# A change to a kernel

A Trainium2 kernel in raw Bass. Each change is traced through the code before it is run; then its result is given, and at the end why.

## The inputs

The reference program's inputs, by name, type and shape:

~~~text
x: float32 [2, 1024, 256]
ctx_768: float32 [2, 77, 192]
L0_attn_W_in: float32 [2064, 256]
L0_attn_b_in: float32 [2064]
L0_attn_in_ln_w: float32 [256]
L0_attn_in_ln_b: float32 [256]
L0_attn_W_out: float32 [256, 512]
L0_attn_out_ln_w: float32 [256]
L0_attn_out_ln_b: float32 [256]
L0_attn_smear_factor: float32 [16]
L0_attn_log_scale: float32 [16]
L0_xattn_Wq: float32 [256, 1024]
L0_xattn_Wk: float32 [192, 1024]
L0_xattn_Wv: float32 [192, 1024]
L0_xattn_Wout: float32 [1024, 256]
L0_xattn_bout: float32 [256]
L0_ffn_gate_w: bfloat16 [32, 256]
L0_ffn_bias: float32 [32]
L0_ffn_W1: bfloat16 [32, 256, 128]
L0_ffn_W3: bfloat16 [32, 256, 128]
L0_ffn_W2: bfloat16 [32, 128, 256]
L0_ffn_sw1: bfloat16 [128, 256]
L0_ffn_sw3: bfloat16 [128, 256]
L0_ffn_sw2: bfloat16 [256, 128]
L1_attn_Wq: float32 [256, 1024]
L1_attn_Wk: float32 [256, 256]
L1_attn_Wv: float32 [256, 256]
L1_attn_Wo: float32 [1024, 256]
L1_xattn_Wq: float32 [256, 256]
L1_xattn_bq: float32 [256]
L1_xattn_Wkv: float32 [512, 192]
L1_xattn_bkv: float32 [512]
L1_xattn_Wo: float32 [256, 256]
L1_xattn_bo: float32 [256]
L1_ffn_Ws1: float32 [256, 128]
L1_ffn_Ws2: float32 [128, 256]
L1_ffn_W1: float32 [8, 256, 128]
L1_ffn_W2: float32 [8, 128, 256]
L1_ffn_Wr: float32 [256, 8]
L2_attn_Wq: float32 [256, 256]
L2_attn_Wk: float32 [256, 256]
L2_attn_Wv: float32 [256, 256]
L2_attn_Wo: float32 [256, 256]
L2_xattn_Wq: float32 [256, 256]
L2_xattn_Wk: float32 [256, 192]
L2_xattn_Wv: float32 [256, 192]
L2_xattn_Wo: float32 [256, 256]
L2_xattn_bo: float32 [256]
L2_ffn_prototypes: float32 [32, 256]
L2_ffn_B: float32 [32, 16, 256]
L2_ffn_A: float32 [32, 256, 16]
L2_ffn_bias: float32 [32, 256]
L2_ffn_temp: float32 []
L3_attn_W_dq: float32 [128, 256]
L3_attn_W_uq: float32 [256, 128]
L3_attn_W_dkv: float32 [128, 256]
L3_attn_W_uk: float32 [256, 128]
L3_attn_W_uv: float32 [256, 128]
L3_attn_W_o: float32 [256, 256]
L3_xattn_g_x: float32 [256]
L3_xattn_b_x: float32 [256]
L3_xattn_g_c: float32 [192]
L3_xattn_b_c: float32 [192]
L3_xattn_Wq: float32 [256, 1024]
L3_xattn_Wk: float32 [192, 1024]
L3_xattn_Wv: float32 [192, 1024]
L3_xattn_Wo: float32 [1024, 256]
L3_ffn_ln_scale: float32 [256]
L3_ffn_ln_bias: float32 [256]
L3_ffn_attn_w: float32 [256, 256]
L3_ffn_attn_b: float32 [256]
L3_ffn_gate_w: float32 [8, 256]
L3_ffn_w1: float32 [8, 256, 1024]
L3_ffn_b1: float32 [8, 1024]
L3_ffn_w2: float32 [8, 1024, 256]
L3_ffn_b2: float32 [8, 256]
L3_ffn_next_w: float32 [256, 256]
L3_ffn_next_b: float32 [256]
~~~

## The kernel

This version passes the check below. Parts that the changes do not touch are left out, as marked.

~~~python
from contextlib import ExitStack, contextmanager
import concourse.bass as bass
from concourse import mybir
F32 = mybir.dt.float32
U32 = mybir.dt.uint32
BF16 = mybir.dt.bfloat16
ALU = mybir.AluOpType
ACT = mybir.ActivationFunctionType
AX = mybir.AxisListType
P = 128
D = 256
DC = D // P
B, T = 2, 1024
N = B * T
NT = N // P
TB = T // P
M = 77
CTX = 192
EPS = 1e-5
GT = 4
GN = GT * P
NG = N // GN
# ... lines 23 to 36 left out
class Count:
    def __init__(self, eng, sem, n, turn):
        self.eng, self.sem, self.n, self.turn, self.at = eng, sem, n, turn, 0
# ... lines 40 to 49 left out
class Phase:
    def __init__(self, k, name):
        self.k, self.name, self.ctx, self.sems, self.s = k, name, ExitStack(), [], {}
    def sb(self, name, shape, dt=F32):
        return self.ctx.enter_context(self.k.nc.sbuf_tensor(f"{self.name}_{name}", shape, dt))
# ... lines 55 to 67 left out
def weight_rows(w, kc=None):
    return w.rearrange("(c p) n -> p c n", p=P)
class Tail:
    def __init__(self, ph, x_in, bias=None, pre=None):
        self.ph, self.x_in, self.bias, self.pre = ph, x_in, bias, pre
# ... lines 73 to 86 left out
        ph.sems_of("y_ready xin_ld r_done chain ve_ready sd_ready xn_ready xn_turned xts_ready")
        self.norms = 2 if pre else 1
        self.n_chain = (self.norms - 1) * (3 * GT + 3) + (bias is not None) + 2 * GT + 1
    def load(self, sp, g):
        ph = self.ph
# ... lines 92 to 94 left out
        sp.dma_start(self.xin[:], self.x_in[ds(g * GN, GN), :].rearrange("(t p) d -> p t d", p=P)).then_inc(ph.s["xin_ld"], 16)
    def _norm(self, dve, ch, g, n, src, dst, done=None):
        ph = self.ph
# ... lines 98 to 115 left out
        else:
            ins.then_inc(done, 1)
    def vector(self, dve, g):
        ph = self.ph
        ch = Count(dve, ph.s["chain"], self.n_chain, g)
        rows = ph.k.xr[:, g * GT:(g + 1) * GT, :]
# ... lines 122 to 132 left out
        if self.x_in is not None:
            dve.wait_ge(ph.s["xin_ld"], 16 * g + 16)
        r, xin = self.r[:], rows if self.x_in is None else self.xin[:]
# ... lines 136 to 144 left out
    def scalar(self, act, g):
        ph = self.ph
        for n in range(self.norms):
            act.wait_ge(ph.s["ve_ready"], self.norms * g + n + 1)
            act.activation(self.sd[:], self.ve[:], ACT.Sqrt).then_inc(ph.s["sd_ready"], 1)
        act.wait_ge(ph.s["xn_turned"], g + 1)
        act.activation(ph.k.xtr[:, :, g * GN:(g + 1) * GN], self.tp, ACT.Copy).then_inc(ph.s["xts_ready"], 1)
    def tensor(self, pe, g):
        ph = self.ph
        pe.wait_ge(ph.s["xn_ready"], g + 1)
        after(pe, ph.s["xts_ready"], g)
        for c in range(DC):
# ... lines 157 to 163 stand in the diff
    xc = ph.sb("n_xc", [P, NG, GT, D])
    wb = ph.sb("n_wb", [P, 2, DC])
    stats, mv = ph.sb("n_stats", [P, NG, GT, 6]), ph.sb("n_mv", [P, NG, GT, 2])
    ve, sd, rs = (ph.sb(n, [P, NG, GT]) for n in ("n_ve", "n_sd", "n_rs"))
    ph.sems_of("n_wb_ld n_chain n_ve_ready n_sd_ready n_xc_ready n_turned n_upper n_ready n_lower")
    xin_ld = [ph.sem(f"n_xin_ld{g}") for g in range(NG)] if x_in is not None else None
    @block.sync
    def _(sp):
        for g in range(NG) if x_in is not None else ():
            sp.dma_start(xin[:, g, :, :], x_in[g * GN:(g + 1) * GN, :].rearrange("(t p) d -> p t d", p=P)).then_inc(xin_ld[g], 16)
        sp.dma_start(wb[:, 0, :], w_col).then_inc(ph.s["n_wb_ld"], 16)
        sp.dma_start(wb[:, 1, :], b_col).then_inc(ph.s["n_wb_ld"], 16)
    @block.vector
    def _(dve):
        ch = Count(dve, ph.s["n_chain"], 0, 0)
        def moments(g):
            if x_in is not None:
# ... lines 181 to 193 left out
                ins = dve.tensor_scalar(xc[:, g, t, :], xin[:, g, t, :], mv[:, g, t, 0:1], rs[:, g, t:t + 1], ALU.subtract, ALU.mult)
            ins.then_inc(ph.s["n_xc_ready"], 1)
        def lower(g):
            t = slice(g * GN, (g + 1) * GN)
            dve.wait_ge(ph.s["n_upper"], g + 1)
            dve.tensor_tensor(parts[1][:, :, t], xnt[:, :, t], parts[0][:, :, t], ALU.subtract).then_inc(ph.s["n_lower"], 1)
        moments(0)
        for g in range(NG):
# ... lines 202 to 207 stand in the diff
            lower(g)
    @block.scalar
    def _(act):
        act.wait_ge(ph.s["n_wb_ld"], 32)
        def columns(g):
            act.wait_ge(ph.s["n_turned"], g + 1)
            for c in range(DC):
                ins = act.activation(xnt[:, c, g * GN:(g + 1) * GN], TP[g % NB][:, c, :], ACT.Identity, scale=wb[:, 0, c:c + 1], bias=wb[:, 1, c:c + 1])
            ins.then_inc(ph.s["n_ready"], 1)
            if parts:
                act.wait_ge(ph.s["n_ready"], g + 1)
                act.activation(parts[0][:, :, g * GN:(g + 1) * GN], xnt[:, :, g * GN:(g + 1) * GN], ACT.Copy).then_inc(ph.s["n_upper"], 1)
        for g in range(NG):
            act.wait_ge(ph.s["n_ve_ready"], g + 1)
# ... lines 222 to 227 stand in the diff
        for g in range(NG):
            pe.wait_ge(ph.s["n_xc_ready"], g + 1)
            if g >= NB:
                pe.wait_ge(ph.s["n_ready"], g - NB + 1)
            for c in range(DC):
# ... lines 233 to 238 stand in the diff
        self.turns, self.values, self.group, self.first, self.last = turns, values, group, first, last
def causal_units(dh):
    per = min(TB, 512 // dh)
    units = []
    for b in range(B):
        for i in range(TB):
            w = (i + 1) * P
# ... lines 246 to 248 left out
            units.append(Unit([b * TB + i], scores, i * P, [(0, w)], [(0, 0, w)], turns,
                              [[(j * P, b * TB + j) for j in range(i + 1)]], n // per, n % per == 0, n % per == per - 1))
            units[-1].slot, units[-1].per = n % per, per
    return units
def cross_units(dh, keys, n_blocks):
    units = []
    step = P if n_blocks == 1 else 2 * P
    for u in range(NT // GT):
# ... lines 257 to 263 left out
        units[-1].slot, units[-1].per = 0, GT
        units[-1].step = step
    return units
def attention(k, name, units, heads, dk, dh, qt, kt, v_all, o_all, kv_of=1, n_keys=N, key_rows=P):
    nc = k.nc
    cross = units[0].mask_at is None
    HB = min(2, heads)
# ... lines 271 to 276 left out
    before = [sum(len(u.turns) for u in units[:i]) for i in range(U + 1)]
    G = before[-1]
    OG = units[-1].group + 1
    per = units[0].per
    with Phase(k, name) as ph:
# ... lines 282 to 290 left out
        ph.sems_of("passed scores max_done exps turned moved values normed recips")
        q_ld, k_ld = [ph.sem(f"q_ld{p}") for p in range(HB)], [ph.sem(f"k_ld{p}") for p in range(HB)]
        v_ready = [ph.sem(f"v_ready{p}") for p in range(HB)]
        S = [k.ps[:, 0:2, :].rearrange("p b c -> p (b c)"), k.ps[:, 2:4, :].rearrange("p b c -> p (b c)")]
        TP = [k.ps[:, 4, :], k.ps[:, 5, :]]
        O = [k.ps[:, 6, :], k.ps[:, 7, :]]
        steps = [(p, u) for p in range(HB) for u in range(U)]
        W = HB * U
        def groups_before(n):
            return (n // U) * G + before[n % U]
        with nc.Block() as block:
            @block.sync
            def _(sp):
                with times(sp, turns) as t:
                    base = t * W
                    for p in range(HB):
# ... lines 307 to 313 left out
                        sp.dma_start(qs[:, p, :, :], src_q).then_inc(q_ld[p], 16)
                        sp.dma_start(ks[:, p, :, :], src_k).then_inc(k_ld[p], 16)
            @block.gpsimd
            def _(pool):
                if not small:
                    return
                with times(pool, turns) as t:
                    for p in range(HB):
                        kh = t * HB + p if kv_of == 1 else (t * HB) // kv_of
                        pool.wait_ge(ph.s["values"], t * W + (p + 1) * U)
                        pool.sem_inc(ph.s["passed"], 1)
                        pool.tensor_copy(vs[:, p, :, :], v_all[0:key_rows, :, ds(kh * dh, dh)]).then_inc(v_ready[p], 1)
            @block.tensor
            def _(pe):
                pe.sem_inc(ph.s["values"], W)
                with times(pe, turns) as t:
                    base = t * W
                    def scores(n):
                        p, i = steps[n]
                        u = units[i]
                        if i == 0:
                            pe.wait_ge(q_ld[p], 16 * t + 16)
                            pe.wait_ge(k_ld[p], 16 * t + 16)
# ... lines 337 to 397 left out
            def _(dve):
                dve.sem_inc(ph.s["moved"], 2)
                dve.sem_inc(ph.s["normed"], 2)
                with times(dve, turns) as t:
# ... lines 402 to 423 left out
                    def norm(n):
# ... lines 425 to 447 left out
class Stack:
    def __init__(self, dh, q_parts, k_parts, rows, max_rows, m0, m_row, m_chunk, q_fill=1.0):
        self.dh, self.q_parts, self.k_parts, self.rows, self.max_rows = dh, q_parts, k_parts, rows, max_rows
        self.m0, self.m_row, self.m_chunk, self.q_fill = m0, m_row, m_chunk, q_fill
# ... lines 452 to 458 left out
class Step:
    def __init__(self, turn, batch, q0, heads, firsts, merge, units):
        self.turn, self.batch, self.q0, self.heads = turn, batch, q0, heads
        self.firsts, self.merge, self.units = firsts, merge, units
class First:
    def __init__(self, p, tile, n, step, key, w, chunk, masked):
        self.p, self.tile, self.n, self.step, self.key, self.w, self.chunk, self.masked = p, tile, n, step, key, w, chunk, masked
class Second:
    def __init__(self, key, vb, off, masked, first, last):
        self.key, self.vb, self.off, self.masked, self.first, self.last = key, vb, off, masked, first, last
class Plan:
    def __init__(self, steps, key_rows, n_keys, lead, invert_at, spread_at):
        self.steps, self.key_rows, self.n_keys = steps, key_rows, n_keys
        self.lead, self.invert_at, self.spread_at = lead, invert_at, spread_at
        self.units = [(s, u) for s, st in enumerate(steps) for u in st.units]
        self.first_unit = [sum(len(st.units) for st in steps[:s]) for s in range(len(steps) + 1)]
        self.merges = [sum(st.merge for st in steps[:s]) for s in range(len(steps) + 1)]
# ... lines 476 to 478 left out
    def lay(self, PR, C, ones):
# ... lines 480 to 484 left out
        before = [add(it) for s in range(self.lead) for it in self.maxima(s)]
        for s, st in enumerate(self.steps):
# ... lines 487 to 492 left out
            parts = []
# ... lines 494 to 498 left out
            total, done, spent, all_cost = sum(p[2] for p in parts), 0, 0, sum(cost)
# ... lines 500 to 508 left out
def causal_plan(H, G, spread_at=2):
# ... lines 510 to 528 left out
class FirstSlot:
    def __init__(self, k, name, keep, plan, G, stack, q, kk, kv_of=1, q_pos=None, k_pos=None, side=None):
        self.plan, self.G, self.stack, self.q, self.kk, self.kv_of, self.q_pos, self.k_pos = plan, G, stack, q, kk, kv_of, q_pos, k_pos
        C, self.GB, self.KH = len(stack.rows), T // QC, G if kv_of == 1 else 1
        where = {"side": side} if side else {}
        self.qs = keep.enter_context(k.nc.sbuf_tensor(f"{name}_qs0", [P, C, self.GB, G, QC], F16, **where))
        self.ks = keep.enter_context(k.nc.sbuf_tensor(f"{name}_ks0", [P, self.KH, C, plan.n_keys], F16, **where))
        self.s = {n: k.nc.alloc_semaphore(f"{name}_first_{n}") for n in ("filled", "loading", "loaded")}
        self.sems = list(self.s.values())
# ... lines 538 to 547 left out
        for c, r0, part in self.stack.q_parts:
# ... lines 549 to 554 left out
        for c, r0, part in self.stack.k_parts:
# ... lines 556 to 563 left out
def packed_attention(k, name, plan, G, stack, q, kk, v_all, o_t, kv_of=1, q_pos=None, k_pos=None, gate=None, split=False, scratch=None, first=None):
# ... lines 565 to 579 left out
    SR = P // 4
    SLOTS = 5 if split else 4 if pairs else 3
    LAG = 2 if split else 0
    FULL = 3
    def by_dve(n):
        return False
    def lows(n):
        return sum(not by_dve(m) for m in range(n + 1)), sum(by_dve(m) for m in range(n + 1))
# ... lines 588 to 594 left out
    items, before, beside, rest = plan.lay(PR, C, not own_sums)
# ... lines 596 to 607 left out
    with Phase(k, name) as ph:
# ... lines 609 to 643 left out
        with nc.Block() as block:
# ... lines 645 to 761 left out
            def _(pe):
# ... lines 763 to 850 left out
                def totals(n):
# ... lines 852 to 854 left out
                    if split:
                        if u.first and s:
                            pe.wait_ge(s_["evac"], EV * s)
                        for half, p_part in enumerate((ph_hi, ph_lo)):
                            for p in range(G):
                                r0 = (half * G + p) * SR
# ... lines 861 to 1020 left out
def project_columns(k, name, o_t, FC, wo, x_in, bias=None, pre=None):
# ... lines 1022 to 1033 left out
            def _(sp):
                sp.dma_start(w[:], weight_rows(wo)).then_inc(ph.s["w_ld"], 16)
                tail.load(sp, 0)
                if bias is not None:
                    sp.dma_start(tail_bias[:], bias).then_inc(ph.s["w_ld"], 16)
                if pre:
                    sp.dma_start(own[0][:], pre[0]).then_inc(ph.s["w_ld"], 16)
                    sp.dma_start(own[1][:], pre[1]).then_inc(ph.s["w_ld"], 16)
                for g in range(1, NG):
                    tail.load(sp, g)
# ... lines 1044 to 1057 left out
            def _(act):
                for g in range(NG):
                    tail.scalar(act, g)
            @block.vector
            def _(dve):
                dve.wait_ge(ph.s["w_ld"], n_ld)
                for g in range(NG):
                    tail.vector(dve, g)
def turn_out(k, name, o_t, dh, MR, x_in):
    nc = k.nc
    FC = o_t.shape[1]
# ... lines 1069 to 1076 left out
            def _(sp):
                for g in range(NG):
                    tail.load(sp, g)
# ... lines 1080 to 1092 left out
            def _(act):
                for g in range(NG):
                    tail.scalar(act, g)
            @block.vector
            def _(dve):
                for g in range(NG):
                    tail.vector(dve, g)
def project_out(k, name, o_all, F, wo, x_in, bias=None, pre=None, gate=None):
    nc = k.nc
    FC = F // P
# ... lines 1103 to 1111 left out
        TP = [k.ps[:, 0, :], k.ps[:, 1, :]]
# ... lines 1113 to 1132 left out
            def _(pool):
                for g in range(NG) if gate is not None else ():
                        after(pool, ph.s["o_turned"], max(g - 1, 0) * FC)
                        tiles = slice(g * GT, (g + 1) * GT)
                        pool.tensor_tensor(gated[:, g % 2, :, :], o_all[:, tiles, :], gate[:, tiles, :], ALU.mult).then_inc(ph.s["o_ready"], 1)
# ... lines 1138 to 1162 left out
            def _(act):
                for g in range(NG):
                    if wo is not None:
                        after(act, ph.s["y_ready"], max(g - 1, 0))
                        for c in range(FC):
                            act.wait_ge(ph.s["o_turned"], g * FC + c + 1)
                            act.activation(o_cols[:, g % 2, c, :], TP[(g * FC + c) % 2][:], ACT.Copy).then_inc(ph.s["o_moved"], 1)
                    if g:
                        tail.scalar(act, g - 1)
                tail.scalar(act, NG - 1)
            @block.vector
            def _(dve):
                if n_ld:
                    dve.wait_ge(ph.s["w_ld"], n_ld)
                for g in range(NG):
                    tail.vector(dve, g)
def l0_self_attention(k, x_in, x_out):
    nc, a = k.nc, k.a
    H, E = 16, 512
    DH = E // H
    EC = E // P
    HPC = P // DH
    qt, kt = halves_of(k, "l0_q", E), halves_of(k, "l0_k", E)
    q_pos, k_pos = k.dram("l0_q_pos", [H, 3, N], F16), k.dram("l0_k_pos", [H, 3, N], F16)
    with ExitStack() as keep:
# ... lines 1188 to 1191 left out
        with Phase(k, "l0p") as ph:
# ... lines 1193 to 1199 left out
            xnt = ph.sb("xnt", [P, DC, N])
# ... lines 1201 to 1216 left out
            DONE = 1 + CH + EC + TB
            with nc.Block() as block:
# ... lines 1219 to 1294 left out
                def _(act):
# ... lines 1296 to 1299 left out
                    for b in range(B):
                        done = b * DONE
# ... lines 1302 to 1324 left out
                def _(dve):
# ... lines 1326 to 1333 left out
                    for b in range(B):
                        done = b * DONE
# ... lines 1336 to 1339 left out
                        parts = Count(dve, ph.s["pos_parts"], 6, b)
# ... lines 1341 to 1368 left out
        with nc.sbuf_tensor("l0_o_t", [P, EC, N], F32) as o_t:
            packed_attention(k, "l0a", plan, 4, STACK_32, qt, kt, v_all, o_t, q_pos=q_pos, k_pos=k_pos, gate=gate, first=early)
            project_columns(k, "l0o", o_t, EC, a["L0_attn_W_out"], x_in, pre=(a["L0_attn_out_ln_w"], a["L0_attn_out_ln_b"]))
class Job:
    def __init__(self, parts, kind, scale=1.0, bias=None, dsts=None, n_dst=0, dst=None, needs=0, head=None):
        self.head = head
        self.parts, self.kind, self.scale, self.bias, self.dsts, self.n_dst, self.dst, self.needs = \
            parts, kind, scale, bias, dsts, n_dst, dst, needs
def column_parts(w, xs, c):
    def parts(b):
# ... lines 1379 to 1382 left out
def row_parts(w, xs, c0, F, j0):
    def parts(b):
# ... lines 1385 to 1388 left out
def project_in(k, ph, jobs, loads, rope=None, split=False, ahead=None, early=None):
    nc = k.nc
    NJ = len(jobs)
# ... lines 1392 to 1402 left out
    rows = [j for j in range(NJ) if jobs[j].kind == "rows"]
    R = len(firsts)
    out_of = [[sum(jobs[i].n_dst for i in range(j) if i % 2 == s and jobs[i].kind == "store") for j in range(NJ + 1)] for s in range(2)]
    with nc.Block() as block:
# ... lines 1407 to 1465 left out
        def _(act):
# ... lines 1467 to 1470 left out
            for b in range(B):
                for j, job in enumerate(jobs):
# ... lines 1473 to 1495 left out
                    else:
                        F = job.parts(0)[0][1]
# ... lines 1498 to 1566 left out
def l0_cross_to_l1_self_attention(k, x_in, x_out):
    nc, a = k.nc, k.a
    H, KV, DH = 16, 4, 64
    HF = DH // 2
    FQ, FK = H * DH, KV * DH
    qt, kt = halves_of(k, "l1_q", FQ), halves_of(k, "l1_k", FK)
    with ExitStack() as keep:
# ... lines 1574 to 1603 left out
        with nc.sbuf_tensor("l1_o_t", [P, FQ // P, N], F32) as o_t:
            packed_attention(k, "l1a", plan, 2, STACK_64, qt, kt, v_all, o_t, kv_of=H // KV, split=True, first=early, scratch=k.xtr.rearrange("p c n -> p (c n)"))
            project_columns(k, "l1o", o_t, FQ // P, a["L1_attn_Wo"], None)
def l2_self_attention(k, x_in, x_out):
    nc, a = k.nc, k.a
    qt, kt = k.dram("l2_qt", [1, D, N]), k.dram("l2_kt", [1, D, N])
# ... lines 1610 to 1621 left out
def l3_self_attention(k, x_in, x_out):
    nc, a = k.nc, k.a
    H, DH = 16, 16
    qt, kt = halves_of(k, "l3_q", D), halves_of(k, "l3_k", D)
    with ExitStack() as keep:
        MR = 2 * DH
        v_all = keep.enter_context(nc.sbuf_tensor("l3_v_all", [P, NT, H * MR], F32))
        o_t = keep.enter_context(nc.sbuf_tensor("l3_o_t", [P, H * MR // P, N], F32))
# ... lines 1630 to 1632 left out
        with Phase(k, "l3e") as ph:
            ph.sems_of("w_ld prod copied padded")
            uq, uk, uv = (ph.sb(n, [P, DC, P]) for n in ("uq", "uk", "uv"))
            wo = ph.sb("wo", [P, DC, D])
# ... lines 1637 to 1640 left out
                def _(sp):
                    for dst, src in ((uq, "W_uq"), (uk, "W_uk"), (uv, "W_uv"), (wo, "W_o")):
                        sp.dma_start(dst[:], weight_rows(a[f"L3_attn_{src}"])).then_inc(ph.s["w_ld"], 16)
                    sp.dma_start(dq[:], a["L3_attn_W_dq"]).then_inc(ph.s["w_ld"], 16)
                @block.gpsimd
                def _(pool):
                    pool.memset(by_head[:, :, :, DH:MR], 1.0).then_inc(ph.s["padded"], 1)
                    pool.wait_ge(ph.s["padded"], 1)
# ... lines 1649 to 1660 left out
                def _(act):
                    for n, (dst, src) in enumerate(((inner[:], k.ps[:, 0, 0:P]), (v_eff[:, 0, :], k.ps[:, 1, 0:D]), (k_eff[:, 0, :], k.ps[:, 2, 0:D]))):
                        act.wait_ge(ph.s["prod"], n + 1)
                        act.activation(dst, src, ACT.Copy).then_inc(ph.s["copied"], 1)
                    act.wait_ge(ph.s["copied"], 3)
# ... lines 1666 to 1681 left out
def context(k, name, kt, v_all, F, wk, wv, bk=None, bv=None, norm=None, pad=None):
    nc, a = k.nc, k.a
    FC = F // P
    CR = CTX - P
    NM = B * M
    W = min(F, 512)
    with Phase(k, name) as ph:
        ca, cb = ph.sb("ca", [P, NM]), ph.sb("cb", [P, NM])
# ... lines 1690 to 1700 left out
            rows = ph.sb("rows", [M, B, CTX])
# ... lines 1702 to 1709 left out
        bank = [k.ps[:, 0, :], k.ps[:, 1, :]]
        n_v = B * (F // W)
        with nc.Block() as block:
# ... lines 1713 to 1724 left out
            def _(pool):
                for t in (cb, wkb, wvb):
                    pool.memset(t[CR:P, :], 0.0).then_inc(ph.s["cleared"], 1)
                pool.wait_ge(ph.s["cleared"], 3)
                pool.memset(v_all[CR:P], 0.0).then_inc(ph.s["v_cleared"], 1)
# ... lines 1730 to 1773 left out
            def _(dve):
                dve.wait_ge(ph.s["ld"], 16 * len(loads))
                if norm is not None:
                    for b in range(B):
                        dve.bn_stats(stats[:, b, :], rows[:, b, :]).then_inc(ph.s["chain"], 1)
                    dve.wait_ge(ph.s["chain"], B)
                    dve.memset(gap[:], 0.0)
                    for b in range(B):
                        dve.bn_aggr(mv[:, b, :], stats[:, b, :]).then_inc(ph.s["chain"], 1)
                    dve.wait_ge(ph.s["chain"], 2 * B)
                    dve.tensor_scalar(ve[:], mv[:, :, 1], EPS, None, ALU.add).then_inc(ph.s["chain"], 1)
                    dve.wait_ge(ph.s["sd_ready"], 1)
                    dve.reciprocal(rs[:], sd[:]).then_inc(ph.s["chain"], 1)
                    dve.wait_ge(ph.s["chain"], 2 * B + 2)
                    for b in range(B):
                        ins = dve.tensor_scalar(rows[:, b, :], rows[:, b, :], mv[:, b, 0:1], rs[:, b:b + 1], ALU.subtract, ALU.mult)
                    ins.then_inc(ph.s["chain"], 1)
# ... lines 1791 to 1795 left out
                for i in range(n_v):
                    b, f = i // (F // W), i % (F // W)
                    dve.wait_ge(ph.s["prods"], FC + i + 1)
# ... lines 1799 to 1812 left out
def cross_attention(k, name, H, DH, wq, wk, wv, wo, scale, bq=None, bk=None, bv=None, bo=None,
                    norm=None, shared_keys=False):
    nc = k.nc
    F = H * DH
    FC = F // P
    stack = None if shared_keys else {16: STACK_16, 64: STACK_64}[DH]
    if stack:
        qt = halves_of(k, f"{name}_q", F)
        kt = {part: k.dram(f"{name}_k_{part}", [F, B * M], F16) for part in "hl"}
    else:
        qt, kt = k.dram(f"{name}_qt", [H, DH, N]), k.dram(f"{name}_kt", [H, DH, B * M])
    with ExitStack() as keep:
        G = 4 if DH <= 32 else 2
        FV = H * P // G if stack else F
        v_all = keep.enter_context(nc.sbuf_tensor(f"{name}_v_all", [P, B, FV], F32))
        if stack:
            o_t = keep.enter_context(nc.sbuf_tensor(f"{name}_o_t", [P, FV // P, N], F32))
# ... lines 1830 to 1835 left out
        with Phase(k, f"{name}p") as ph:
# ... lines 1837 to 1839 left out
            if bq is not None:
                b_q, b_s = ph.sb("b_q", [P, FC]), ph.sb("b_s", [P, FC])
                ph.sems_of("b_ld b_scaled")
                with nc.Block() as block:
                    @block.sync
                    def _(sp):
                        sp.dma_start(b_q[:], bq).then_inc(ph.s["b_ld"], 16)
                    @block.vector
                    def _(dve):
                        dve.wait_ge(ph.s["b_ld"], 16)
                        dve.tensor_scalar(b_s[:], b_q[:], scale, None, ALU.mult).then_inc(ph.s["b_scaled"], 1)
                        dve.wait_ge(ph.s["b_scaled"], 1)
            jobs = [Job(column_parts(w, xs, c), "store", scale=scale, bias=None if bq is None else b_s[:, c:c + 1], dsts=to_halves(qt, c) if stack else to_flat(qt, c), n_dst=2 if stack else 1)
                    for c in range(FC)]
            project_in(k, ph, jobs, loads, split=stack is not None, early=early if stack else None)
        if stack:
            packed_attention(k, f"{name}a", plan, G, stack, qt, kt, v_all, o_t, first=early)
            project_columns(k, f"{name}o", o_t, FV // P, wo, None, bias=bo)
        else:
            attention(k, f"{name}a", cross_units(DH, M, B if shared_keys else 1), H, DH, DH, qt, kt, v_all, o_all, n_keys=B * M, key_rows=M)
            project_out(k, f"{name}o", o_all, F, wo, None, bias=bo)
def cross_operators(k, name, H, DH, shared, m_all, vp, wqt, wk, wv, wo, scale, norm=None, columns=None, parts=None):
    nc, a = k.nc, k.a
    F = H * DH
    FC = F // P
    CR = CTX - P
    NM = B * M
    per = P // DH
    with Phase(k, name) as ph:
        ca, cb = ph.sb("ca", [P, NM]), ph.sb("cb", [P, NM])
        wks, wvs = ph.sb("wk", [P, 2, F]), ph.sb("wv", [P, 2, F])
        wq, wos = ph.sb("wq", [P, FC, D]), ph.sb("wo", [P, FC, D])
        kt, vt = ph.sb("kt", [P, FC, NM]), ph.sb("vt", [P, FC, NM])
        v_st = [ph.sb(f"v_st{i}", [M, H * B, D], F16) for i in range(2)]
        first = [(wks[:, 0, :], wk[0:P, :]), (wks[0:CR, 1, :], wk[P:CTX, :])]
        if norm is None:
            first += [(ca[:], a["ctx_T"][0:P, :]), (cb[0:CR, :], a["ctx_T"][P:CTX, :])]
        else:
            rows = ph.sb("rows", [M, B, CTX])
            stats, mv = ph.sb("stats", [M, B, 6]), ph.sb("mv", [M, B, 2])
            ve, sd, rs = ph.sb("ve", [M, B]), ph.sb("sd", [M, B]), ph.sb("rs", [M, B])
            na, nb = ph.sb("na", [P, 2]), ph.sb("nb", [CR, 2])
            gap = ph.sb("gap", [M, 1])
# ... lines 1883 to 1909 stand in the diff
            @block.gpsimd
# ... lines 1911 to 1963 stand in the diff
                if n < n_m:
                    h, c = divmod(n - n_v, DC)
                    src = bank[n % 4][:, 0:NM].rearrange("p (b m) -> p b m", m=M)
                    if shared:
                        return m_all[part][:, c, 0, h * NM:(h + 1) * NM].rearrange("p (b m) -> p b m", m=M), src, scale
# ... lines 1969 to 1979 stand in the diff
                    act.wait_ge(ph.s["turned"], 1)
# ... lines 1981 to 1994 stand in the diff
                        dve.bn_stats(stats[:, b, :], rows[:, b, :]).then_inc(ph.s["chain"], 1)
                    dve.wait_ge(ph.s["chain"], B)
                    dve.memset(gap[:], 0.0)
                    for b in range(B):
                        dve.bn_aggr(mv[:, b, :], stats[:, b, :]).then_inc(ph.s["chain"], 1)
                    dve.wait_ge(ph.s["chain"], 2 * B)
                    dve.tensor_scalar(ve[:], mv[:, :, 1], EPS, None, ALU.add).then_inc(ph.s["chain"], 1)
                    dve.wait_ge(ph.s["sd_ready"], 1)
                    dve.reciprocal(rs[:], sd[:]).then_inc(ph.s["chain"], 1)
                    dve.wait_ge(ph.s["chain"], 2 * B + 2)
# ... lines 2005 to 2016 stand in the diff
                    dst, src, factor = place(n, 1)
                    if n < n_v:
                        ins = dve.tensor_copy(dst, src)
                    else:
# ... lines 2021 to 2026 stand in the diff
        self.held, self.k = ph, ph.k
        self.acc = ph.sb("acc", [P, NT, D])
        self.of_slot = ph.sb("of_slot", [P, NT, K0], U32)
        self.weight = ph.sb("weight", [P, K0, NT])
        self.ys = ph.k.dram("f0_ys", [SLOTS0, D])
        self.GS = 12
    def begin(self, ph):
# ... lines 2034 to 2038 left out
        ph.sems_of("added r_done chain ve_ready sd_ready xn_ready xn_turned xts_ready")
        self.g_ld = [ph.sem(f"g_ld{i}") for i in range(self.GS)]
        self.chain = None
        self.TP = [self.k.ps[:, 4:6, :], self.k.ps[:, 6:8, :]]
    def gather(self, pool, i0, i1):
        for i in range(i0, i1):
            t, j = divmod(i, K0)
# ... lines 2046 to 2049 left out
    def add(self, dve, i0, i1):
        for i in range(i0, i1):
            t, j = divmod(i, K0)
# ... lines 2053 to 2057 left out
    def moments(self, dve, g):
        k, s_, b = self.k, self.s, g % 2
        ch = self.chain = self.chain or Count(dve, s_["chain"], 0, 0)
        group = slice(g * GT, (g + 1) * GT)
# ... lines 2062 to 2084 left out
    def moved(self, act, g):
        act.wait_ge(self.s["xn_turned"], g + 1)
        act.activation(self.k.xtr[:, :, g * GN:(g + 1) * GN], self.TP[g % 2], ACT.Copy).then_inc(self.s["xts_ready"], 1)
    def columns(self, pe, g):
# ... lines 2089 to 2095 left out
class Routes:
    def __init__(self, ph, out):
        self.ph, self.s, self.out = ph, ph.s, out
        self.acc, self.of_slot = out.acc, out.of_slot
        self.gates, self.flat = (ph.sb(n, [P, NT, E0]) for n in ("gates", "flat"))
        self.tops = ph.sb("tops", [P, NT, 8])
        self.to_slot = ph.sb("to_slot", [P, NT, K0], U32)
        self.wall = ph.sb("wall", [P, E0 + 1, 6 * P], BF16)
        ph.sems_of("wall_ld scattered")
# ... lines 2105 to 2108 left out
class Router:
    def __init__(self, ph, keep):
        self.ph, self.keep, self.s, self.chain = ph, keep, ph.s, None
# ... lines 2112 to 2114 left out
        self.before, self.before_b, self.ones = ph.sb("before", [P, P]), ph.sb("before_b", [P, P], BF16), ph.sb("ones", [P, P], BF16)
# ... lines 2116 to 2124 left out
        self.place = k.ps[:, 7, GT * E0:2 * GT * E0].rearrange("p (t e) -> p t e", e=E0)
    def load(self, sp):
        a = self.ph.k.a
        for dst, src in ((self.wgb[:], weight_rows(a["L0_ffn_gate_w"])), (self.bias[:], a["L0_ffn_bias"]), (self.before[:], a["c_before"]), (self.slot[:], a["c_slot"])):
# ... lines 2129 to 2207 left out
        rows = slice(g * GT, (g + 1) * GT)
# ... lines 2209 to 2224 left out
def cross_rows(k, name, H, shared, ms, vp, xs, bo=None, keep=None, following=None):
# ... lines 2226 to 2228 left out
    HB = 512 // KS
# ... lines 2230 to 2240 left out
    with Phase(k, name) as ph:
# ... lines 2242 to 2256 left out
        TP = [k.ps[:, 3, :], k.ps[:, 4, :]]
# ... lines 2258 to 2260 left out
        with nc.Block() as block:
# ... lines 2262 to 2308 left out
            def _(pe):
# ... lines 2310 to 2345 left out
                def columns(g, c):
# ... lines 2347 to 2385 left out
            def _(act):
# ... lines 2387 to 2414 left out
                def columns(g, c):
# ... lines 2416 to 2536 left out
def fused_cross(k, name, H, DH, wqt, wk, wv, wo, scale, bo=None, norm=None, shared=False, own=None, route=None, ahead=None):
    sets = 1 if shared else B
    CW = H * M * (B if shared else 1)
    vp = [k.dram(f"{name}_vp{i}", [H * B * M, D], F16) for i in range(2)]
    with ExitStack() as keep:
        ms = [keep.enter_context(k.nc.sbuf_tensor(f"{name}_m{i}", [P, DC, sets, CW], F16)) for i in range(2)]
        xs = [keep.enter_context(k.nc.sbuf_tensor(f"{name}_x{i}", [P, DC, N], F16)) for i in range(2)]
        with ExitStack() as first:
            xnt = first.enter_context(k.nc.sbuf_tensor(f"{name}_xnt", [P, DC, N], F32)) if own else None
# ... lines 2546 to 2549 left out
def l0_cross_attention(k, route):
    a = k.a
    H, DH = 8, 128
# ... lines 2553 to 2610 left out
        H = [k.ps[:, 2 + i, :].rearrange("p (m n) -> p m n", n=CAP0) for i in range(2)]
# ... lines 2612 to 2635 left out
            def _(pool):
                for i in range(GT * K):
                    route.scatter(pool, (NG - 1) * GT + i // K, i % K)
                for e in range(E):
                    pool.wait_ge(s_["hid_hi"], e + 1)
                    pool.tensor_tensor(h_parts[:, e % HP, 1, :], hid[:, e % HP, :], h_parts[:, e % HP, 0, :], ALU.subtract).then_inc(s_["hid_lo"], 1)
# ... lines 2642 to 2792 left out
def l1_feed_forward(k, x_in, x_out):
# ... lines 2794 to 2797 left out
    LAG = 3
# ... lines 2799 to 2823 left out
        H = [k.ps[:, 0, :], k.ps[:, 1, :]]
# ... lines 2825 to 2849 left out
            def _(pool):
                pool.memset(tmp[4][:], 1.0).then_inc(s_["conv"], 1)
                pool.memset(gates[:], 0.0).then_inc(s_["cleared"], 1)
                pool.wait_ge(s_["conv"], 1)
                pool.memset(tmp[4][:, :, 0:1], 0.0).then_inc(s_["conv"], 1)
# ... lines 2855 to 3073 left out
def l2_feed_forward(k, x_in, x_out):
    nc, a = k.nc, k.a
    E, R = 32, 16
    ER = E * R
    RC = ER // P
# ... lines 3079 to 3088 left out
        low, cols = ph.sb("low", [P, 2, ER]), ph.sb("cols", [P, 2, RC, P])
# ... lines 3090 to 3097 left out
        TP = [k.ps[:, 2, :], k.ps[:, 3, :]]
# ... lines 3099 to 3105 left out
            def _(sp):
                sp.dma_start(pt[:], weight_rows(a["L2_ffn_prototypes"])).then_inc(s_["p_ld"], 16)
                sp.dma_start(temp[:, 0:1], a["L2_ffn_temp"]).then_inc(s_["p_ld"], 16)
                for dst, src in ((wb[:], weight_rows(a["L2_ffn_B"])), (wa[:], weight_rows(a["L2_ffn_A"])), (bias[:], a["L2_ffn_bias"])):
                    sp.dma_start(dst, src).then_inc(s_["w_ld"], 16)
            @block.gpsimd
            def _(pool):
                pool.memset(ones[:], 1.0).then_inc(s_["conv"], 1)
                pool.memset(reset[:], 1.0).then_inc(s_["conv"], 1)
                pool.wait_ge(s_["conv"], 2)
                pool.memset(reset[:, :, 0:1], 0.0).then_inc(s_["conv"], 1)
# ... lines 3117 to 3338 left out
class LastExperts:
    E, HID = 8, 1024
    def __init__(self, k, keep):
        self.k, E, HC = k, self.E, self.HID // P
        def tile(name, shape):
            return keep.enter_context(k.nc.sbuf_tensor(f"f3_{name}", shape, F32, side="right"))
# ... lines 3345 to 3359 left out
        for dst, src in ((self.cf[:, 0], weight_rows(a["L3_ffn_attn_w"])), (self.cf[:, 1], weight_rows(a["L3_ffn_next_w"])), (self.bat[:], a["L3_ffn_attn_b"]),
                         (self.bnx[:], a["L3_ffn_next_b"]), (self.b1[:], a["L3_ffn_b1"].rearrange("e p c -> p e c")), (self.b2[:], a["L3_ffn_b2"].rearrange("e p c -> p e c")),
                         (self.wb[:, 0, :], a["L3_ffn_ln_scale"]), (self.wb[:, 1, :], a["L3_ffn_ln_bias"])):
# ... lines 3363 to 3413 left out
        xnt = ph.sb("xnt", [P, DC, N])
# ... lines 3415 to 3427 left out
        H = [k.ps[:, i, :] for i in range(3)]
# ... lines 3429 to 3431 left out
        TP = [[k.ps[:, 4, :], k.ps[:, 5, :]], [k.ps[:, 6, :], k.ps[:, 2, :]], XA, XA]
        by_expert = r[:].rearrange("p (h e) d -> p h e d", e=E)
        rows = k.xr.rearrange("p (h e) d -> p h e d", e=E)
# ... lines 3435 to 3692 left out
        self.ps = nc.alloc_psum_tensor("ps", [P, 8, 512], F32)
        self.ident = nc.alloc_sbuf_tensor("ident", [P, P], F32)
# ... lines 3695 to 3700 left out
        self.xtr = self.res[:, NT * D:2 * NT * D].rearrange("p (c n) -> p c n", n=N)
# ... lines 3702 to 3710 left out
            def _(sp):
                sp.dma_start(k.ident[:], k.a["c_ident"]).then_inc(ph.s["ld"], 16)
                sp.dma_start(idf[:, 0, :], k.a["c_mask"]).then_inc(ph.s["ld"], 16)
                sp.dma_start(idf[:, 1, :], k.a["c_mask_t"]).then_inc(ph.s["ld"], 16)
                sp.wait_ge(ph.s["ld"], 48)
            @block.vector
            def _(dve):
                dve.wait_ge(ph.s["ld"], 48)
                dve.tensor_copy(k.ident_b[:], k.ident[:]).then_inc(ph.s["conv"], 1)
                dve.tensor_copy(k.mask[:], idf[:, 0, :]).then_inc(ph.s["conv"], 1)
                dve.tensor_copy(k.mask_t[:], idf[:, 1, :]).then_inc(ph.s["conv"], 1)
                dve.wait_ge(ph.s["conv"], 3)
# ... lines 3723 to 3733 left out
    def rows(v, n=P):
# ... lines 3735 to 3837 left out
~~~

## The check

Each version is built for the chip and then run in the instruction-level simulator with its race detector on. The run must end, and the outputs must be finite and agree with the reference within bounds. A version can fail by a data race, a semaphore race, a deadlock, NaN or inf, wrong values, a read of memory that it has not written, or a refusal by the build. The simulator fills memory that was never written with NaN and refuses most reads of bytes that still belong to an earlier tile. The race detector takes semaphore waits and drains, with what follows from them, as order. Queue order serves between TensorE's matmuls and transposes, except in the row-tile case below; on another engine it does not order a compute instruction's write after an earlier compute instruction's read, whatever the distance. It also counts as data races, when nothing orders them, two engines on one PSUM bank and 32-partition quadrant, reads included; two matmuls from different row tiles of one tiling mode into one bank and quadrant; and two Pool instructions in which different Q7 cores both read or both write the same 16 partitions, the cores being counted from each operand's start partition. A wait on an engine's compute instruction covers its earlier compute instructions. Most reads of SBUF or PSUM bytes last written under another tensor's name are refused, padding included.

## Change 1, to the kernel above

~~~diff
--- before.py
+++ after.py
@@ -157,7 +157,7 @@
             for t in range(GT):
                 ins = pe.transpose(self.tp[:, c, t * P:(t + 1) * P], ph.k.xr[:, g * GT + t, c * P:(c + 1) * P], ph.k.ident[:])
         ins.then_inc(ph.s["xn_turned"], 1)
-def norm_program(ph, block, x_in, xnt, w_col, b_col, TP, parts=None):
+def norm_program(ph, block, x_in, xnt, w_col, b_col, TP, parts=None, within=None):
     k = ph.k
     NB = len(TP)
     xin = ph.sb("n_xin", [P, NG, GT, D]) if x_in is not None else k.xr.rearrange("p (g t) d -> p g t d", t=GT)
@@ -202,6 +202,8 @@
             if g + 1 < NG:
                 moments(g + 1)
             normed(g)
+            if within:
+                within.vector(dve, g)
             if parts and g >= 2:
                 lower(g - 2)
         for g in range(NG - 2, NG) if parts else ():
@@ -222,6 +224,8 @@
             act.activation(sd[:, g, :], ve[:, g, :], ACT.Sqrt).then_inc(ph.s["n_sd_ready"], 1)
             if g >= 1:
                 columns(g - 1)
+            if within:
+                within.scalar(act, g)
         columns(NG - 1)
     @block.tensor
     def _(pe):
@@ -233,6 +237,11 @@
                 for t in range(GT):
                     ins = pe.transpose(TP[g % NB][:, c, t * P:(t + 1) * P], xc[:, g, t, c * P:(c + 1) * P], k.ident[:])
             ins.then_inc(ph.s["n_turned"], 1)
+            if within:
+                within.tensor(pe, g)
+class Within:
+    def __init__(self):
+        self.tensor = self.scalar = self.vector = None
 class Unit:
     def __init__(self, tiles, scores, mask_at, maxima, exps, turns, values, group, first, last):
         self.tiles, self.scores, self.mask_at, self.maxima, self.exps = tiles, scores, mask_at, maxima, exps
@@ -1883,27 +1892,27 @@
             first = [(rows[:], a["ctx_rows"]), (na[:], norm[0:P, :]), (nb[:], norm[P:CTX, :])] + first
         second = [(wvs[:, 0, :], wv[0:P, :]), (wvs[0:CR, 1, :], wv[P:CTX, :])]
         ph.sems_of("k_ld v_ld q_ld o_ld cleared chain sd_ready turned cols prods by_act by_dve vp_st x_upper x_lower")
+        within = Within() if columns is not None else None
         bank = [k.ps[:, i, :] for i in range(4)]
         n_k, n_v = FC, 2 * FC
-        n_m = n_v + DC * H
-        NJ = n_m + B * H
+        n_m = n_v + B * H
+        NJ = n_m + DC * H
+        SHARES = (0, 0, n_k, n_v)
         def acts(n):
             return (n + 1) // 2 if n <= n_v else n_v // 2 + n - n_v
         def lowers(n):
             return n // 2 if n <= n_v else n_v // 2 + n - n_v
         with nc.Block() as block:
-            if columns is not None:
-                norm_program(ph, block, None, *columns, [k.ps[:, 6:8, :]], parts=parts)
             @block.sync
             def _(sp):
                 for dst, src in first:
                     sp.dma_start(dst, src).then_inc(ph.s["k_ld"], 16)
-                sp.dma_start(wq[:], weight_rows(wqt)).then_inc(ph.s["q_ld"], 16)
                 for dst, src in second:
                     sp.dma_start(dst, src).then_inc(ph.s["v_ld"], 16)
                 sp.dma_start(wos[:], weight_rows(wo)).then_inc(ph.s["o_ld"], 16)
-                sp.wait_ge(ph.s["by_act"], acts(NJ))
-                sp.wait_ge(ph.s["by_dve"], lowers(NJ))
+                sp.dma_start(wq[:], weight_rows(wqt)).then_inc(ph.s["q_ld"], 16)
+                sp.wait_ge(ph.s["by_act"], acts(n_m))
+                sp.wait_ge(ph.s["by_dve"], lowers(n_m))
                 for dst, src in zip(vp, v_st):
                     sp.dma_start(dst.rearrange("(e m) d -> m e d", m=M), src[:]).then_inc(ph.s["vp_st"], 16)
                 sp.wait_ge(ph.s["vp_st"], 32)
@@ -1911,53 +1920,6 @@
             def _(pool):
                 for t in (cb[CR:P, :], wks[CR:P, 1, :], wvs[CR:P, 1, :]):
                     pool.memset(t, 0.0).then_inc(ph.s["cleared"], 1)
-            @block.tensor
-            def _(pe):
-                pe.wait_ge(ph.s["cleared"], 3)
-                pe.wait_ge(ph.s["k_ld"], 16 * len(first))
-                if norm is not None:
-                    pe.wait_ge(ph.s["chain"], 2 * B + 3)
-                    for b in range(B):
-                        pe.transpose(k.ps[:, 4, b * P:b * P + M], rows[:, b, 0:P], k.ident[0:M, 0:M])
-                        ins = pe.transpose(k.ps[0:CR, 5, b * P:b * P + M], rows[:, b, P:CTX], k.ident[0:M, 0:M])
-                    ins.then_inc(ph.s["turned"], 1)
-                    pe.wait_ge(ph.s["cols"], 2 * B)
-                def free(n):
-                    if n >= 4:
-                        last = n - 4
-                        if last >= n_v or last % 2:
-                            pe.wait_ge(ph.s["by_dve"], lowers(last + 1))
-                        else:
-                            pe.wait_ge(ph.s["by_act"], acts(last + 1))
-                n = 0
-                for w in (wks, wvs):
-                    if w is wvs:
-                        pe.wait_ge(ph.s["v_ld"], 32)
-                    for c in range(FC):
-                        free(n)
-                        pe.matmul(bank[n % 4][:, 0:NM], w[:, 0, c * P:(c + 1) * P], ca[:], start=True, stop=False)
-                        pe.matmul(bank[n % 4][:, 0:NM], w[:, 1, c * P:(c + 1) * P], cb[:], start=False, stop=True).then_inc(ph.s["prods"], 1)
-                        n += 1
-                pe.wait_ge(ph.s["q_ld"], 16)
-                pe.wait_ge(ph.s["by_act"], acts(n_k))
-                pe.wait_ge(ph.s["by_dve"], lowers(n_k))
-                for h in range(H):
-                    r0 = h % per * DH
-                    for c in range(DC):
-                        free(n)
-                        pe.matmul(bank[n % 4][:, 0:NM], wq[r0:r0 + DH, h // per, c * P:(c + 1) * P], kt[r0:r0 + DH, h // per, :],
-                                  start=True, stop=True).then_inc(ph.s["prods"], 1)
-                        n += 1
-                pe.wait_ge(ph.s["o_ld"], 16)
-                pe.wait_ge(ph.s["by_act"], acts(n_v))
-                pe.wait_ge(ph.s["by_dve"], lowers(n_v))
-                for h in range(H):
-                    r0 = h % per * DH
-                    for b in range(B):
-                        free(n)
-                        pe.matmul(bank[n % 4][0:M, 0:D], vt[r0:r0 + DH, h // per, b * M:(b + 1) * M], wos[r0:r0 + DH, h // per, :],
-                                  start=True, stop=True).then_inc(ph.s["prods"], 1)
-                        n += 1
             def place(n, part):
                 if n < n_v:
                     return (kt if n < n_k else vt)[:, n % FC, :], bank[n % 4][:, 0:NM], 1.0
@@ -1969,11 +1931,61 @@
                     return m_all[part][:, c, :, h * M:(h + 1) * M], src, scale
                 h, b = divmod(n - n_m, B)
                 return v_st[part][:, h * B + b if shared else b * H + h, :], bank[n % 4][0:M, 0:D], 1.0
-            @block.scalar
-            def _(act):
-                if columns is None:
-                    for g in range(NG):
-                        act.activation(parts[0][:, :, g * GN:(g + 1) * GN], k.xtr[:, :, g * GN:(g + 1) * GN], ACT.Copy).then_inc(ph.s["x_upper"], 1)
+            def turned_context(pe):
+                pe.wait_ge(ph.s["cleared"], 3)
+                pe.wait_ge(ph.s["k_ld"], 16 * len(first))
+                if norm is not None:
+                    pe.wait_ge(ph.s["chain"], 2 * B + 3)
+                    for b in range(B):
+                        pe.transpose(k.ps[:, 4, b * P:b * P + M], rows[:, b, 0:P], k.ident[0:M, 0:M])
+                        ins = pe.transpose(k.ps[0:CR, 5, b * P:b * P + M], rows[:, b, P:CTX], k.ident[0:M, 0:M])
+                    ins.then_inc(ph.s["turned"], 1)
+                    pe.wait_ge(ph.s["cols"], 2 * B)
+            def free(pe, n):
+                if n >= 4:
+                    last = n - 4
+                    if last >= n_v or last % 2:
+                        pe.wait_ge(ph.s["by_dve"], lowers(last + 1))
+                    else:
+                        pe.wait_ge(ph.s["by_act"], acts(last + 1))
+            def products(pe, n0, n1):
+                for n in range(n0, n1):
+                    if n == n_k:
+                        pe.wait_ge(ph.s["v_ld"], 32)
+                    if n == n_v:
+                        pe.wait_ge(ph.s["o_ld"], 16)
+                        pe.wait_ge(ph.s["by_act"], acts(n_v))
+                        pe.wait_ge(ph.s["by_dve"], lowers(n_v))
+                    if n == n_m:
+                        pe.wait_ge(ph.s["q_ld"], 16)
+                    free(pe, n)
+                    if n < n_v:
+                        w, c = (wks, n) if n < n_k else (wvs, n - n_k)
+                        pe.matmul(bank[n % 4][:, 0:NM], w[:, 0, c * P:(c + 1) * P], ca[:], start=True, stop=False)
+                        ins = pe.matmul(bank[n % 4][:, 0:NM], w[:, 1, c * P:(c + 1) * P], cb[:], start=False, stop=True)
+                    elif n < n_m:
+                        h, b = divmod(n - n_v, B)
+                        r0 = h % per * DH
+                        ins = pe.matmul(bank[n % 4][0:M, 0:D], vt[r0:r0 + DH, h // per, b * M:(b + 1) * M], wos[r0:r0 + DH, h // per, :],
+                                        start=True, stop=True)
+                    else:
+                        h, c = divmod(n - n_m, DC)
+                        r0 = h % per * DH
+                        ins = pe.matmul(bank[n % 4][:, 0:NM], wq[r0:r0 + DH, h // per, c * P:(c + 1) * P], kt[r0:r0 + DH, h // per, :],
+                                        start=True, stop=True)
+                    ins.then_inc(ph.s["prods"], 1)
+            def place(n, part):
+                if n < n_v:
+                    return (kt if n < n_k else vt)[:, n % FC, :], bank[n % 4][:, 0:NM], 1.0
+                if n >= n_m:
+                    h, c = divmod(n - n_m, DC)
+                    src = bank[n % 4][:, 0:NM].rearrange("p (b m) -> p b m", m=M)
+                    if shared:
+                        return m_all[part][:, c, 0, h * NM:(h + 1) * NM].rearrange("p (b m) -> p b m", m=M), src, scale
+                    return m_all[part][:, c, :, h * M:(h + 1) * M], src, scale
+                h, b = divmod(n - n_v, B)
+                return v_st[part][:, h * B + b if shared else b * H + h, :], bank[n % 4][0:M, 0:D], 1.0
+            def context_columns(act):
                 if norm is not None:
                     act.wait_ge(ph.s["chain"], 2 * B + 1)
                     act.activation(sd[:], ve[:], ACT.Sqrt).then_inc(ph.s["sd_ready"], 1)
@@ -1981,14 +1993,14 @@
                     for b in range(B):
                         act.activation(ca[:, b * M:(b + 1) * M], k.ps[:, 4, b * P:b * P + M], ACT.Identity, scale=na[:, 0:1], bias=na[:, 1:2]).then_inc(ph.s["cols"], 1)
                         act.activation(cb[0:CR, b * M:(b + 1) * M], k.ps[0:CR, 5, b * P:b * P + M], ACT.Identity, scale=nb[:, 0:1], bias=nb[:, 1:2]).then_inc(ph.s["cols"], 1)
-                for n in range(NJ):
+            def evictions(act, n0, n1):
+                for n in range(n0, n1):
                     if n < n_v and n % 2:
                         continue
                     act.wait_ge(ph.s["prods"], n + 1)
                     dst, src, factor = place(n, 0)
                     act.activation(dst, src, ACT.Copy, scale=factor).then_inc(ph.s["by_act"], 1)
-            @block.vector
-            def _(dve):
+            def context_rows(dve):
                 if norm is not None:
                     dve.wait_ge(ph.s["k_ld"], 16 * len(first))
                     for b in range(B):
@@ -2005,12 +2017,8 @@
                     for b in range(B):
                         ins = dve.tensor_scalar(rows[:, b, :], rows[:, b, :], mv[:, b, 0:1], rs[:, b:b + 1], ALU.subtract, ALU.mult)
                     ins.then_inc(ph.s["chain"], 1)
-                if columns is None:
-                    for g in range(NG):
-                        t = slice(g * GN, (g + 1) * GN)
-                        dve.wait_ge(ph.s["x_upper"], g + 1)
-                        dve.tensor_tensor(parts[1][:, :, t], k.xtr[:, :, t], parts[0][:, :, t], ALU.subtract).then_inc(ph.s["x_lower"], 1)
-                for n in range(1, NJ):
+            def lower_evictions(dve, n0, n1):
+                for n in range(max(n0, 1), n1):
                     if n < n_v and n % 2 == 0:
                         continue
                     dve.wait_ge(ph.s["prods"], n + 1)
@@ -2021,6 +2029,46 @@
                         dve.wait_ge(ph.s["by_act"], acts(n + 1))
                         ins = dve.scalar_tensor_tensor(out=dst, in0=src, scalar=factor, in1=place(n, 0)[0], op0=ALU.mult, op1=ALU.subtract)
                     ins.then_inc(ph.s["by_dve"], 1)
+            if columns is not None:
+                def inner_tensor(pe, g):
+                    if g == 1:
+                        turned_context(pe)
+                    if g > 1:
+                        products(pe, SHARES[g - 1], SHARES[g])
+                def inner_scalar(act, g):
+                    if g == 1:
+                        context_columns(act)
+                    if g > 1:
+                        evictions(act, SHARES[g - 1], SHARES[g])
+                def inner_vector(dve, g):
+                    if g == 1:
+                        context_rows(dve)
+                    if g > 1:
+                        lower_evictions(dve, SHARES[g - 1], SHARES[g])
+                within.tensor, within.scalar, within.vector = inner_tensor, inner_scalar, inner_vector
+                norm_program(ph, block, None, *columns, [k.ps[:, 6:8, :]], parts=parts, within=within)
+            done = n_v if columns is not None else 0
+            @block.tensor
+            def _(pe):
+                if columns is None:
+                    turned_context(pe)
+                products(pe, done, NJ)
+            @block.scalar
+            def _(act):
+                if columns is None:
+                    for g in range(NG):
+                        act.activation(parts[0][:, :, g * GN:(g + 1) * GN], k.xtr[:, :, g * GN:(g + 1) * GN], ACT.Copy).then_inc(ph.s["x_upper"], 1)
+                    context_columns(act)
+                evictions(act, done, NJ)
+            @block.vector
+            def _(dve):
+                if columns is None:
+                    context_rows(dve)
+                    for g in range(NG):
+                        t = slice(g * GN, (g + 1) * GN)
+                        dve.wait_ge(ph.s["x_upper"], g + 1)
+                        dve.tensor_tensor(parts[1][:, :, t], k.xtr[:, :, t], parts[0][:, :, t], ALU.subtract).then_inc(ph.s["x_lower"], 1)
+                lower_evictions(dve, done, NJ)
                 dve.wait_ge(ph.s["x_lower" if columns is None else "n_lower"], NG)
 class Combine:
     def __init__(self, ph):
~~~

### Trace

1. Hunks in order.
 - `norm_program` gains `within=None`. `within.vector(dve, g)` goes after `normed(g)`, `within.scalar(act, g)` after `columns(g - 1)`, and `within.tensor(pe, g)` after the `n_turned` increment. A class `Within` is added.
 - In `cross_operators`, `n_m = n_v + B * H` and `NJ = n_m + DC * H` swap the order of the two late product kinds, and `SHARES` is new.
 - `norm_program(...)` moves from before `@block.sync` to near the end of the Block.
 - In the sync body the `wq` load goes behind `wos`, and the store waits use `acts(n_m)` and `lowers(n_m)`.
 - The tensor body becomes `turned_context`, `free` and `products`; `place` is defined again.
 - The scalar and vector bodies become helpers. Three inner functions and the shorter bodies starting at `done` follow.
 - Semaphores touched include `k_ld v_ld q_ld o_ld prods by_act by_dve cols turned chain cleared sd_ready x_upper x_lower`, plus the n_ set of `norm_program`. PSUM: banks 0 to 5, and 6 to 7 for the norm.

2. Group count and shares. N = 2048 and GN = 512, so NG = 4 and g runs 0 to 3. `SHARES = (0, 0, n_k, n_v)` gives: g=0 nothing, g=1 the context, g=2 products 0 to n_k, g=3 products n_k to n_v. Then `products(pe, done, NJ)` runs n_v to NJ. Every index is covered exactly once on PE. ACT takes even n below n_v and all n after; DVE takes odd n below n_v and all n after. `acts` and `lowers` still count these, because n_v = 2*FC is even.

3. Removed waits. The old `wq`/`kt` loop waited for `acts(n_k)` and `lowers(n_k)`. Is `kt` still complete at its read? Those products now start at n_m, after the n == n_v trip with `pe.wait_ge(ph.s["by_act"], acts(n_v))` and `lowers(n_v)`, which are larger counts. This also covers `vt`. `q_ld` is waited at n == n_m, `o_ld` at n == n_v, `v_ld` at n == n_k. No load wait is lost.

4. `place`. The first definition still names the old ranges: its `if n < n_m` would send index n_v to `m_all`. Does anything call it? The second `def place` in the same scope rebinds the name, and the helper bodies look it up when called, after that. It sends n >= n_m to `m_all` and n_v to n_m to `v_st`, in agreement with `products`.

5. Bank reuse. Product n goes to bank n % 4. For n=4, last=0 is even and below n_v, so PE waits for `by_act` >= acts(1) = 1. For n=5, last=1 waits for `by_dve` >= lowers(2) = 1. For last >= n_v, PE waits on DVE, which itself waits for `acts(n + 1)`, so both readers are finished. Banks 4 and 5 hold the context transposes, and 6 to 7 the norm transposes, so the interleaving puts no two uses in one bank.

6. Interleaving of PE, ACT and DVE, provided the loads arrive. At g=1 with a norm, DVE does `normed(1)`, then `context_rows`, which waits for `sd_ready`. ACT gives that after `columns(0)`, which needs only `n_turned` 1. PE reaches `turned_context` after the transposes of group 1, which need `n_xc_ready` 2 and `n_ready` 1, both already produced. At g=2 ACT does Sqrt 2 and `columns(1)` before the evictions, so DVE can complete `normed(2)` and PE can start products 0 to n_k. Among these three engines no cycle appears.

7. The SP queue. `norm_program` has its own sync body: `sp.dma_start(wb[:, 0, :], w_col).then_inc(ph.s["n_wb_ld"], 16)` and the same for `b_col`. Both sync bodies belong to one Block and one engine. The Trainium skill's architecture page says that each engine has its own single instruction stream with one program counter, so the two bodies follow one another in the order in which they are given. Earlier, `norm_program` was called first, so the `wb` loads preceded the `cross_operators` loads. Now the `cross_operators` `@block.sync` stands first and `norm_program` is called after it.

8. What does that first SP body wait for before it ends? After its loads it has `sp.wait_ge(ph.s["by_act"], acts(n_m))`, `sp.wait_ge(ph.s["by_dve"], lowers(n_m))`, the `vp` stores, and `sp.wait_ge(ph.s["vp_st"], 32)`. Only behind these are the two `wb` loads issued. A semaphore wait holds the issuing sequencer, as the DMA page states, so the `wb` loads cannot slip past.

9. Who raises `by_act`? Only `evictions` on ACT. In the `columns` case ACT's first instruction stream is the norm's scalar body, opening with `act.wait_ge(ph.s["n_wb_ld"], 32)`. Nothing printed besides the two delayed loads increments `n_wb_ld`. So ACT stands at `n_wb_ld` = 0 wanting 32, while SP stands at `by_act` = 0 wanting acts(n_m) = FC + B*H > 0. Neither can move.

10. The others follow: ACT never issues `n_sd_ready`, so DVE, which needs it for the reciprocal in the elided lines of `normed`, and PE at `n_xc_ready` stop as well. Is the `columns` path used? `fused_cross` builds `xnt` when `own` is given; the call lines are left out, but `columns` exists for that and the change is made for it. With `columns` None, `norm_program` is not called and the order does no harm: the context and products run as before.

11. Weighing. Index ranges, rebinding, banks and the removed waits all hold. The moved call puts the `wb` loads behind waits that depend on them, on every schedule, before any eviction runs. The forecast is a cycle between SP and ACT, a deadlock.

Verdict before the run: it deadlocks (chance of passing: 4 in 100).

### Result

The version deadlocked.

~~~text
DeadlockException: Deadlock detected!
simulate(): machine quiescent with 33 timeline(s) still parked — deadlock:
  core 0 I-31036: parked on SemWait { wait: SyncWait { sync_type: semaphore, id: 110, ant_name: Some("x3c_by_act"), wait_mode: sem_ge_imm, wait_value: Some(40), wait_reg: None }, receive_overhead_ns: 0 }
  core 0 I-31074: parked on SemWait { wait: SyncWait { sync_type: semaphore, id: 118, ant_name: Some("x3c_n_sd_ready"), wait_mode: sem_ge_imm, wait_value: Some(1), wait_reg: None }, receive_overhead_ns: 7 }
  core 0 I-31164: parked on SemWait { wait: SyncWait { sync_type: semaphore, id: 115, ant_name: Some("x3c_n_wb_ld"), wait_mode: sem_ge_imm, wait_value: Some(32), wait_reg: None }, receive_overhead_ns: 4 }
[cut]
~~~

## Trying a fix

Steps 7 to 9 found it: I-31036 is SP at `x3c_by_act` 40, which is `acts(n_m)` = FC + B*H with FC 8, H 16; I-31164 is ACT at `x3c_n_wb_ld` 32; I-31074 likely DVE at `x3c_n_sd_ready`. The message is cut. The `wb` loads must precede SP's store waits.

~~~diff
--- before.py
+++ after.py
@@ -1904,6 +1904,5 @@
             return n // 2 if n <= n_v else n_v // 2 + n - n_v
         with nc.Block() as block:
-            @block.sync
-            def _(sp):
+            def loads_and_stores(sp):
                 for dst, src in first:
                     sp.dma_start(dst, src).then_inc(ph.s["k_ld"], 16)
@@ -2048,4 +2047,7 @@
                 within.tensor, within.scalar, within.vector = inner_tensor, inner_scalar, inner_vector
                 norm_program(ph, block, None, *columns, [k.ps[:, 6:8, :]], parts=parts, within=within)
+            @block.sync
+            def _(sp):
+                loads_and_stores(sp)
             done = n_v if columns is not None else 0
             @block.tensor
~~~

SP now issues both `wb` loads before any wait on `by_act`, so ACT passes `n_wb_ld` and the groups advance as step 6 traced. Without `columns` SP's instructions are unchanged. No count, buffer or space total changes. The remaining risk is a race in the interleaved evictions, which the deadlock kept from running; the bank waits and the `kt` and `vt` waits look complete, so passing is likely. Chance of passing: 88 in 100.

The patched version passed the check.

The pass confirms the cause and, as far as the check reaches, the interleaving traced in steps 2 to 6; the patched version was not run on a chip. The patch cures the fault, gives up no part of the change and adds no wait. "FC 8, H 16" is a guess at the left-out call: the printed lines give B = 2 and FC = H*DH // 128, and with the message FC + B*H = 40. The unused first `place` remains, harmless.

## Why change 1 failed

Bodies given to one engine in one Block run in the order in which the code gives them, because an engine has one instruction stream. A load queued behind a wait on the same engine is not issued until that wait passes, so it must not feed the work that the wait needs. Before the change SP waited on the same semaphores, but the early `norm_program` call kept the two `wb` loads ahead of those waits. A chip would hang too, since the skill's DMA page puts semaphore waits on the issuing sequencer.

The trace in hindsight. Steps 7 to 9 decided it, and they hold: the order of the two sync bodies, the SP wait, and ACT's opening wait. The count `acts(n_m)` recounts: n_v // 2 = FC and n_m - n_v = B*H. Step 10 rested partly on left-out lines, the call that passes `columns` and the elided part of `normed`; the deadlock settles that the path is taken. Its remark that without `columns` the products run as before is too broad: the swap of `n_m` reorders them there too, though SP's queue holds no `wb` load in that case. Step 6 assumed that the loads arrive; the patched version supplies them in time, and its pass bears out that no cycle lies among PE, ACT and DVE.

To carry over. When a change moves a call that adds bodies to a Block's engines, write out each engine's queue in the new order, the DMA-issuing queue included, and check that no load now stands behind a wait which needs that load.
